# A change to a kernel

A Trainium2 kernel in raw Bass. Each change is traced through the code before it is run; then its result is given, and at the end why.

## The inputs

The reference program's inputs, by name, type and shape:

~~~text
x: float32 [32, 64, 128]
ctx_1024: float32 [32, 1601, 128]
mask_BxS2_bk0: bool [32, 1601]
L0_xattn_ln_x_g: float32 [128]
L0_xattn_ln_x_b: float32 [128]
L0_xattn_ln_l_g: float32 [128]
L0_xattn_ln_l_b: float32 [128]
L0_xattn_Wq: float32 [128, 1024]
L0_xattn_Wkv: float32 [128, 2048]
L0_xattn_Wout: float32 [1024, 128]
L0_xattn_ln_o_g: float32 [128]
L0_xattn_ln_o_b: float32 [128]
L0_attn_Wq: float32 [128, 128]
L0_attn_bq: float32 [128]
L0_attn_Wk: float32 [128, 128]
L0_attn_bk: float32 [128]
L0_attn_Wv: float32 [128, 128]
L0_attn_bv: float32 [128]
L0_attn_Wo: float32 [128, 128]
L0_attn_bo: float32 [128]
L0_attn_slopes: float32 [16]
L0_ffn_clip_x: float32 [1]
L0_ffn_clip_down: float32 [1]
L0_ffn_w_gate: float32 [352, 128]
L0_ffn_w_up: float32 [352, 128]
L0_ffn_w_down: float32 [128, 352]
~~~

## The kernel

This version passes the check below. Parts that the changes do not touch are left out, as marked.

~~~python
from contextlib import ExitStack
import numpy as np
import concourse.bass as bass
from concourse import mybir
F32 = mybir.dt.float32
F16 = mybir.dt.float16
BF16 = mybir.dt.bfloat16
U8 = mybir.dt.uint8
I32 = mybir.dt.int32
ALU = mybir.AluOpType
ACT = mybir.ActivationFunctionType
AX = mybir.AxisListType
B, M, N, D, H, E = 32, 64, 1601, 128, 16, 64
HQ = H * M
PAIRS = B // 2
P = 128
# ... lines 17 to 19 left out
SRING = 2
EPS = 1e-5
AH, AE = 16, 8
# ... lines 23 to 27 left out
NEG16, NEG32 = -60000.0, -1e30
LATE = dict(scales=4, round=[5, 6], awT=8, fwT=[9, 10], fwdT=11, wdrow=12)
class Plan:
    def __init__(self, first, at):
        self.FIRST, self.KEYS = first, N - first
        self.FULL = self.KEYS // P
        self.TAIL = self.KEYS - self.FULL * P
        self.CH = self.FULL + 1
        self.TILES = self.CH + 1
        self.PAIRED = self.TAIL <= 64
        self.CTX_DMAS = 3 if self.PAIRED else 2
        self.LAT = 1 if self.PAIRED else 2
        self.steps = []
# ... lines 41 to 52 stand in the diff
    def rows(self, t):
        tile, half = self.steps[t]
# ... lines 55 to 78 stand in the diff
            a_wq, a_bq, a_wk, a_bk, a_wv, a_bv, a_wo, a_bo, slopes, clip_x, clip_d, w_gate, w_up, w_down, out):
    es = ExitStack()
    with es:
        sb = lambda name, shape, dt: es.enter_context(nc.sbuf_tensor(name, shape, dt))
# ... lines 83 to 114 left out
        s_ident = es.enter_context(nc.semaphore("ident"))
# ... lines 116 to 128 left out
        s_jobs_made = es.enter_context(nc.semaphore("jobs_made"))
        s_jobs_taken = es.enter_context(nc.semaphore("jobs_taken"))
# ... lines 131 to 134 left out
        s_lat_stored = es.enter_context(nc.semaphore("lat_stored"))
# ... lines 136 to 138 left out
        s_lt_ready = es.enter_context(nc.semaphore("lt_ready"))
        s_mask32_ready = es.enter_context(nc.semaphore("mask32_ready"))
# ... lines 141 to 147 stand in the diff
        s_moments_a = es.enter_context(nc.semaphore("moments_a"))
        s_moments_b = es.enter_context(nc.semaphore("moments_b"))
# ... lines 150 to 158 left out
        s_qk_hi = es.enter_context(nc.semaphore("qk_hi"))
# ... lines 160 to 190 left out
        s_xhat_ready = es.enter_context(nc.semaphore("xhat_ready"))
        s_xmax_row = es.enter_context(nc.semaphore("xmax_row"))
        s_xmax_one = es.enter_context(nc.semaphore("xmax_one"))
        s_xmax_ready = es.enter_context(nc.semaphore("xmax_ready"))
# ... lines 195 to 200 stand in the diff
        lnT_dram = nc.dram_tensor("lnT_dram", [2, D, TOK], F16).ap()
        ltT_dram = nc.dram_tensor("ltT_dram", [2, D, TOK], F16).ap()
        lt_dram = nc.dram_tensor("lt_dram", [TOK, 2, D], F16).ap()
        den_dram = nc.dram_tensor("den_dram", [2, HQ], F32).ap()
        raw = sb("raw", [P, 2, WHOLE.CH, D], F32)
        xt_h = sb("xt_h", [P, 2, WHOLE.CH, D], F16)
        xt_l = sb("xt_l", [P, 2, WHOLE.CH, D], F16)
        xtT_h = sb("xtT_h", [P, 2, WHOLE.CH * P], F16)
        xtT_l = sb("xtT_l", [P, 2, WHOLE.CH * P], F16)
        qkc_h = sb("qkc_h", [P, 2, HQ], F16)
        qkc_l = sb("qkc_l", [P, 2, HQ], F16)
        qkl_h = sb("qkl_h", [P, HQ], F16)
        qkl_l = sb("qkl_l", [P, HQ], F16)
# ... lines 214 to 217 left out
        maskbias = sb("maskbias", [P, 2, WHOLE.CH], F32)
# ... lines 219 to 236 left out
        def words(at, *shape):
            n = int(np.prod(shape))
            v = arena[:, at:at + n]
            if len(shape) == 2:
                v = v.rearrange("p (a b) -> p a b", a=shape[0])
            if len(shape) == 3:
                v = v.rearrange("p (a b c) -> p a b c", a=shape[0], b=shape[1])
            return v
        wq_sb, wkv_sb = words(0, 1024), words(1024, 2048)
        wqT = words(3072, 8, D)
        wkF = [words(4096, 8, D), words(5120, 8, D)]
        wvF = [words(6144, 8, D), words(7168, 8, D)]
        fold_map = words(8192, 4, D)
        wout_sb = words(10240, 8, D)
        lat = words(11264, PAIRS, D)
        lt_hi = words(13312, 1024).bitcast(F16).rearrange("p (a b) -> p a b", a=PAIRS)
        lt_lo = xtT_l[:, :, :].rearrange("p a b -> p (a b)")[:, 0:2048].rearrange("p (a b) -> p a b", a=PAIRS)
        lnT32 = xtT_h[:, :, :].rearrange("p a b -> p (a b)").bitcast(F32)[:, 0:1024].rearrange("p (a b) -> p a b", a=2)
        mask32 = p32[0:B, :, :].rearrange("p a b -> p (a b)")[:, 0:N + M]
        mask8 = qkl_l[:, :].bitcast(U8)[0:B, 0:N]
        fw = words(10240, 768).rearrange("p (g c n) -> p g c n", g=2, c=3)
        aw = words(11008, 4, D)
        fwd = words(11520, FF)
        diag = words(11872, D)
        lnT_all = x2_all[:, :, :].rearrange("p a b -> p (a b)").bitcast(F16).rearrange("p (a b) -> p a b", a=2)
        ltT_all = xf_all[:, :, :].rearrange("p a b -> p (a b)").bitcast(F16).rearrange("p (a b) -> p a b", a=2)
        u_c = words(0, HQ)
# ... lines 264 to 276 left out
        ident = sb("ident", [P, P], F32)
        ident16 = sb("ident16", [P, P], F16)
        identb = sb("identb", [P, P], BF16)
        ones = sb("ones", [P, P], F32)
# ... lines 281 to 286 left out
        cols = {k: sb(f"col_{k}", [P, 1], F32) for k in ("gx", "bx", "gl", "bl", "bq", "bk")}
        slope_row = sb("slope_row", [P, AH], F32)
        clip_row = sb("clip_row", [P, 2], F32)
        dist = sb("dist", [P, M], F32)
# ... lines 291 to 298 stand in the diff
        rcol = sb("rcol", [P, 8], F32)
        fold_col = sb("fold_col", [P, 3], F32)
# ... lines 301 to 330 left out
        bank = [es.enter_context(nc.psum_tensor(f"bank{k}", [P, 512], F32)) for k in range(8)]
        ubank, sbank, jbank, abank = bank[0:2], bank[2:4], bank[4:6], bank[6:8]
# ... lines 333 to 347 left out
        def heads_of(t, k):
            cl, hg = divmod(k, 4)
# ... lines 350 to 375 left out
        def _(sp):
            def load_ctx(plan, b, par):
                mid = plan.FIRST + plan.FULL * P
                sp.dma_start(raw[:, par, 0:plan.FULL, :], ctx[bass.ds(b, 1), plan.FIRST:mid, :].rearrange("o (p c) d -> (o p) c d", c=plan.FULL)).then_inc(s_ctx_loaded[par], 16)
                for half in range(2 if plan.PAIRED else 1):
                    sp.dma_start(raw[M * half:M * half + plan.TAIL, par, plan.FULL, :], ctx[bass.ds(b, 1), mid:N, :].rearrange("o p d -> (o p) d")).then_inc(s_ctx_loaded[par], 16)
            def load_queries(n):
                sp.dma_start(lnT[:, :, :], lnT_dram[:, :, bass.ds(n * M, M)].rearrange("s d q -> d s q")).then_inc(s_lnT_loaded, 16)
            def load_latents(n, par):
                cols_of = bass.ds(n * M, M)
                sp.dma_start(ltT[:, par, :, :], ltT_dram[:, :, cols_of].rearrange("s d q -> d s q")).then_inc(s_lat_loaded, 16)
# ... lines 387 to 393 stand in the diff
                sp.dma_start(qkc_h[127:128, par, :], mT[:, :]).then_inc(s_shift_loaded, 16)
# ... lines 395 to 408 left out
            def load_x(p):
                if happened(p):
                    sp.wait_ge(s_x1_ready, p)
                sp.dma_start(xpair[:, :], x[bass.ds(p * 2, 2), :, :].rearrange("b q d -> (b q) d")).then_inc(s_x_loaded, 16)
# ... lines 413 to 423 left out
            def attention(plan):
# ... lines 425 to 429 left out
                sp.dma_start(lt_dram[:, 1, :].rearrange("(a p) d -> p a d", p=P), lt_lo).then_inc(s_lat_stored, 16)
# ... lines 431 to 440 left out
                sp.wait_ge(s_jobs_made, plan.JOB_Q + 4)
# ... lines 442 to 451 left out
                def body(i, since, last):
                    for k in range(2):
# ... lines 454 to 458 left out
                        if not last:
                            sp.wait_ge(s_xt_lo_ready, b + 1)
# ... lines 461 to 463 left out
                        if not last:
                            sp.wait_ge(s_jobs_made, (b + 1) * plan.JOBS + plan.JOB_Q + 4)
# ... lines 466 to 491 left out
        def _(pool):
# ... lines 493 to 496 left out
            g.memset(ident[:, :], 0.0).then_inc(s_pool_c, 1)
# ... lines 498 to 510 left out
            g.memset(epsrow[:, :], EPS)
# ... lines 512 to 521 stand in the diff
                pool.wait_ge(s_lat_moments, r + 1)
                g.tensor_tensor(sve[:, :], smv[:, :, 1], epsrow[:, :], ALU.add).then_inc(s_lat_ve, 1)
                pool.wait_ge(s_lat_ve, r + 1)
# ... lines 525 to 531 stand in the diff
                    g.tensor_tensor(ve[:, 0:CH], mv[:, 0:CH, 1], epsrow[:, 0:CH], ALU.add).then_inc(s_ctx_ve, 1)
# ... lines 533 to 549 stand in the diff
                gg, r, slot = (i * 2 + k) * plan.STEPS + t, plan.rows(t), slot_of(plan, k, t)
                pool.wait_ge(s_probs_hi_ready, gg + 1)
                g.tensor_tensor(p_l[0:r, slot, :], p32[0:r, slot, :], p_h[0:r, slot, :], ALU.subtract).then_inc(s_probs_lo_pool, 1)
            def tail(plan, p, s):
                at = plan.at
                if s in (at["P0"], at["P1"]):
                    r = (at["P0"], at["P1"]).index(s)
                    pool.wait_ge(s_moments_a, p * 2 + r + 1)
                    g.tensor_tensor(sve[:, r:r + 1], smv[:, r:r + 1, 1], epsrow[:, 0:1], ALU.add).then_inc(s_ve_a, 1)
                    pool.wait_ge(s_ve_a, p * 2 + r + 1)
                    g.tensor_tensor(srs[:, r:r + 1], sve[:, r:r + 1], nhalf[:, 0:1], ALU.pow).then_inc(s_rstd_a, 1)
                if s in at["KEXP"]:
# ... lines 562 to 565 left out
                    g.tensor_tensor(kexp[:, k, :, :], kT[:, k * M:k * M + M].unsqueeze(1).to_broadcast([P, AH, M]),
                                    blockmask[:, :].unsqueeze(2).to_broadcast([P, AH, M]), ALU.mult).then_inc(s_kexp_ready, 1)
                if s == at["P2"]:
                    pool.wait_ge(s_moments_b, p + 1)
                    g.tensor_tensor(sve[:, 2:3], smv[:, 2:3, 1], epsrow[:, 0:1], ALU.add).then_inc(s_ve_b, 1)
                    pool.wait_ge(s_ve_b, p + 1)
# ... lines 572 to 584 stand in the diff
                with pool.Fori(2, PAIRS - 1) as i:
                    body(i, 2, False)
                body(PAIRS - 1, 2, True)
# ... lines 588 to 594 left out
        def _(act):
# ... lines 596 to 601 left out
            a.activation(ident16[:, :], ident[:, :], ACT.Copy).then_inc(s_ident_cast, 1)
            a.activation(identb[:, :], ident[:, :], ACT.Copy).then_inc(s_ident_cast, 1)
            for kind, k in SETUP:
                bk = setup_bank(kind, k)
                if kind in ("wq", "wk", "wv"):
                    act.wait_ge(s_setup_made, setup_made(kind, k))
                    dst = wqT if kind == "wq" else (wkF if kind == "wk" else wvF)[k // 2]
                    a.activation(dst[:, 4 * (k % 2):4 * (k % 2) + 4, :].rearrange("p c d -> p (c d)"), bk[:, :], ACT.Copy,
                                 scale=E ** -0.5 if kind == "wq" else 1.0).then_inc(s_setup_act, 1)
                if kind == "lnT":
                    act.wait_ge(s_setup_dve, setup_done(kind, k)[1])
                    a.activation(lnT_all[:, 0, 512 * k:512 * k + 512], lnT32[:, k % 2, :], ACT.Copy).then_inc(s_lnT_ready, 1)
                if kind == "ltT":
                    act.wait_ge(s_setup_made, setup_made(kind, k))
                    a.activation(ltT_all[:, k // 2, 1024 * (k % 2):1024 * (k % 2) + 1024], bk[:, :].bitcast(F16), ACT.Copy).then_inc(s_setup_act, 1)
                if kind == "A":
                    act.wait_ge(s_setup_made, setup_made(kind, k))
                    a.activation(heads_of(a_h, k), by_head(bk), ACT.Copy).then_inc(s_a_hi, 1)
                if kind == "B":
                    act.wait_ge(s_setup_made, setup_made(kind, k))
                    a.activation(heads_of(b_w, k), by_head(bk), ACT.Copy).then_inc(s_setup_act, 1)
            def late_weights(s):
                if s == 1:
                    act.wait_ge(s_in_rows, 9 * 16)
                    a.activation(sig[:, :], clip_row[:, :], ACT.Exp, scale=-1.0).then_inc(s_sig_e, 1)
                if s == LATE["awT"]:
# ... lines 628 to 642 stand in the diff
                act.wait_ge(s_scores_ready, gg + 1)
                formed, count = rest_done(plan, b, t, RING)
                if happened(count):
                    act.wait_ge(formed, count)
                if t == plan.LAT:
                    act.wait_ge(s_maskbias_ready, b + 1)
                bias = zrow[0:r, :] if tile == 0 else maskbias[0:r, k, plan.chunk(tile):plan.chunk(tile) + 1]
                a.activation(p32[0:r, slot, :], sbank[t % SRING][0:r, :], ACT.Exp, bias=bias).then_inc(s_probs_ready, 1)
            def heads(plan, i, k, t):
# ... lines 652 to 655 left out
                a.activation(p_h[0:r, slot, :], p32[0:r, slot, :], ACT.Copy).then_inc(s_probs_hi_ready, 1)
            def copy_context_part(plan, b, h):
                act.wait_ge(s_values_done, b * plan.STEPS + plan.STEPS - 1 + h)
                if happened(b):
                    act.wait_ge(s_un_ready, b)
                a.activation(u_c[:, HALF * h:HALF * h + HALF], ubank[h][:, :], ACT.Copy).then_inc(s_uc_copied, 1)
            def copy_latents_part(plan, b, k, h):
                act.wait_ge(s_values_done, b * plan.STEPS + min(h + 1, plan.LAT))
                if happened(b - 1):
                    act.wait_ge(s_un_ready, b - 1)
                a.activation(u_l[:, k, HALF * h:HALF * h + HALF], ubank[h][:, :], ACT.Copy).then_inc(s_ul_copied, 1)
            def tail(plan, p, s):
                at = plan.at
                if s == at["XHT_OUT"]:
                    act.wait_ge(s_attn_a, p * 3 + 2)
                    a.activation(xhT[:, :], abank[0][:, 0:P], ACT.Copy).then_inc(s_xhT_ready, 1)
                if s == at["QKV_OUT"]:
# ... lines 673 to 676 left out
                    a.activation(kT[:, :], abank[0][:, P:2 * P], ACT.Identity, bias=cols["bk"][:, :]).then_inc(s_qk_ready, 1)
# ... lines 678 to 681 left out
                if s in at["PT_OUT"]:
                    m = at["PT_OUT"].index(s)
                    act.wait_ge(s_attn_b, p * 7 + 3 + m)
                    a.activation(pT[:, 4 * m:4 * m + 4, :].rearrange("p h q -> p (h q)"), abank[1][:, :], ACT.Copy).then_inc(s_pT_ready, 1)
                if s == at["CXT_OUT"]:
                    act.wait_ge(s_attn_b, p * 7 + 6)
                    a.activation(cxT[:, :], abank[1][:, 0:P], ACT.Copy).then_inc(s_cxT_ready, 1)
# ... lines 689 to 740 left out
        def _(pe):
# ... lines 742 to 745 left out
            for q, (kind, k) in enumerate(SETUP):
                bk = setup_bank(kind, k)
# ... lines 748 to 764 left out
                if kind == "mask":
                    pe.wait_ge(s_mask32_ready, 1)
                    mid = k.FIRST + k.FULL * P
                    for c in range(k.CH):
                        n = P if c < k.FULL or k.PAIRED else k.TAIL
                        src = mask32[:, k.FIRST + c:mid:k.FULL] if c < k.FULL else mask32[:, mid:mid + n]
# ... lines 771 to 779 left out
                if kind in ("A", "B"):
                    cl, hg = divmod(k, 4)
# ... lines 782 to 795 left out
            def late_weights(s):
# ... lines 797 to 814 left out
                if s == LATE["wdrow"]:
                    pe.wait_ge(s_late_dve, 2)
                    pe.wait_ge(s_diag_ready, 1)
                    mm(abank[0][:, 0:D], ones[:, :], diag, start=True, stop=True).then_inc(s_late_made, 1)
            def job(plan, n, par, j):
                bk, JOBS = jbank[j % 2], plan.JOBS
# ... lines 821 to 847 stand in the diff
                        pe.wait_ge(s_jobs_taken, n * JOBS + plan.JOB_MAX)
                        pe.wait_ge(s_lat_loaded, 48 * n + 48)
                    col = slice(hq_tile * P, hq_tile * P + P)
                    if part < plan.PARTS - 1:
                        op = mm(bk[:, :], qkc_h[:, par, col], xtT_h[:, par, 512 * part:512 * part + 512], start=True, stop=True)
                    else:
                        rest = plan.KEYS - 512 * part
                        mm(bk[:, 0:rest], qkc_h[:, par, col], xtT_h[:, par, 512 * part:plan.KEYS], start=True, stop=True)
                        op = mm(bk[:, rest:rest + M], qkl_h[:, col], ltT[:, par, 0, :], start=True, stop=True)
                else:
                    pe.wait_ge(s_negm_ready, n + 1)
                    op = nc.tensor.transpose(bk[0:8, 0:P], negm[:, :], ident[:, :])
# ... lines 860 to 875 stand in the diff
                b = i * 2 + k
                gg, (tile, half) = b * plan.STEPS + t, plan.steps[t]
                bk = sbank[t % SRING]
                if t == 0:
                    pe.wait_ge(s_jobs_taken, b * plan.JOBS + plan.JOBS)
# ... lines 881 to 901 left out
            def values(plan, b, k, t):
# ... lines 903 to 907 left out
                if tile == 0 and happened(2 * b - 1 + max(halves)):
# ... lines 909 to 915 stand in the diff
                v_h, v_l = (lt[:, k, 0, :], lt[:, k, 1, :]) if tile == 0 else (xt_h[:, k, c, :], xt_l[:, k, c, :])
                for bk, at in parts:
                    mm(bk[:, :], v_h[at, :], p_h[at, slot, :], start=tile < 2, stop=False)
                for bk, at in parts:
                    mm(bk[:, :], v_l[at, :], p_h[at, slot, :], start=False, stop=False)
# ... lines 921 to 923 left out
            def tail(plan, p, s):
                at = plan.at
                if s in at["PROJ"]:
# ... lines 927 to 932 left out
                    for m in range(share * q, share * q + share):
                        cl, h = divmod(m, H)
# ... lines 935 to 937 left out
                if s == at["XHT"]:
                    pe.wait_ge(s_xh_ready, p + 1)
                    nc.tensor.transpose(abank[0][:, 0:P], xh[:, :], ident[:, :]).then_inc(s_attn_a, 1)
# ... lines 941 to 948 left out
                if s in at["SC"]:
                    hf = at["SC"].index(s)
# ... lines 951 to 1046 left out
        def _(dve):
# ... lines 1048 to 1070 left out
            v.tensor_reduce(early[0:B, 0:1], mask32[:, 0:WINDOW.FIRST], AX.X, ALU.max).then_inc(s_early_max, 1)
# ... lines 1072 to 1089 left out
            v.memset(lt_lo[:, :, 127:128], 0.0).then_inc(s_setup_dve, 1)
            for k in range(8):
                dve.wait_ge(s_setup_made, setup_made("A", k))
                dve.wait_ge(s_a_hi, k + 1)
                v.tensor_tensor(heads_of(a_l, k), by_head(setup_bank("A", k)), heads_of(a_h, k), ALU.subtract).then_inc(s_setup_dve, 1)
# ... lines 1095 to 1099 left out
            v.tensor_tensor(lt_lo[:, :, 0:127], lat[:, :, 0:127], lt_hi[:, :, 0:127], ALU.subtract).then_inc(s_lt_ready, 1)
            for kind, k in SETUP:
                bk = setup_bank(kind, k)
                if kind == "lnT":
# ... lines 1104 to 1106 left out
                    v.tensor_scalar(lnT32[:, k % 2, :], bk[:, :], cols["gl"][:, :], cols["bl"][:, :], ALU.mult, ALU.add).then_inc(s_setup_dve, 1)
                    dve.wait_ge(s_lnT_ready, 2 * k + 1)
                    op = v.tensor_tensor(lnT_all[:, 1, 512 * k:512 * k + 512], lnT32[:, k % 2, :], lnT_all[:, 0, 512 * k:512 * k + 512], ALU.subtract)
                    op.then_inc(s_lnT_ready, 1)
                if kind == "mask":
# ... lines 1112 to 1118 stand in the diff
            def round8(dst, src, inv, rws, tmp):
                link(v.tensor_scalar(tmp, src, inv, MAGIC, ALU.mult, ALU.add))
                link(v.tensor_scalar(tmp, tmp, MAGIC, QMAX, ALU.subtract, ALU.min))
                return v.tensor_scalar(dst, tmp, -QMAX - 1.0, None, ALU.max)
            def late_weights(s):
# ... lines 1124 to 1144 left out
                if s in LATE["round"]:
# ... lines 1146 to 1148 left out
                    if gu == 1:
                        round8(fwdq[:, :], fwd, fwd_s[:, 1:2], P, fwd).then_inc(s_fwq_ready, 1)
                        v.tensor_scalar(diag, ident[:, :], fwd_s[:, 0:1], None, ALU.mult).then_inc(s_diag_ready, 1)
# ... lines 1152 to 1157 left out
                    v.tensor_copy(fwdT[:, 0:2, :].rearrange("p c d -> p (c d)"), abank[1][:, :].bitcast(BF16)[:, 0:2 * P])
                    v.tensor_copy(fwdT[0:96, 2, :], abank[1][0:96, :].bitcast(BF16)[:, 2 * P:3 * P]).then_inc(s_late_dve, 1)
# ... lines 1160 to 1169 stand in the diff
                    for c in range(*at["STATS"][t]):
                        v.bn_stats(st[:, c, :], raw[:, par, c, :])
                if t == at["AGGR"]:
                    dve.drain()
                    for c in range(CH):
                        op = v.bn_aggr(mv[:, c, :], st[:, c, :])
                    op.then_inc(s_ctx_moments, 1)
                if t == at["XHAT"]:
                    dve.wait_ge(s_ctx_rstd, n + 1)
# ... lines 1179 to 1184 stand in the diff
                    v.tensor_copy(xt_h[:, par, 0:CH, 0:127], raw[:, par, 0:CH, 0:127]).then_inc(s_xt_hi_ready, 1)
                for j in plan.query_jobs(t):
                    dve.wait_ge(s_jobs_made, n * JOBS + plan.JOB_Q + j + 1)
# ... lines 1188 to 1196 stand in the diff
                    hq_tile, part = divmod(j - plan.JOB_MAX, plan.PARTS)
# ... lines 1198 to 1211 stand in the diff
                        dve.wait_ge(s_shift_loaded, 48 * n)
                    v.tensor_copy(mT[:, :], jbank[plan.JOB_MT % 2][0:8, 0:P]).then_inc(s_jobs_taken, 1)
            def ctx_count(plan, n, par):
                return (n - par) * 8 * plan.CTX_DMAS + 16 * plan.CTX_DMAS
            def rest(plan, i, k, t):
                if t in plan.at["DVE_LO"]:
                    gg, r, slot = (i * 2 + k) * plan.STEPS + t, plan.rows(t), slot_of(plan, k, t)
                    dve.wait_ge(s_probs_hi_ready, gg + 1)
                    v.tensor_tensor(p_l[0:r, slot, :], p32[0:r, slot, :], p_h[0:r, slot, :], ALU.subtract).then_inc(s_probs_lo_dve, 1)
            def normalise(plan, b, par, t, pair):
                if t == plan.at["RDEN"]:
# ... lines 1223 to 1225 left out
                    v.tensor_tensor(rcol[:, :], dcol[:, 0, :], dcol[:, 1, :], ALU.add).then_inc(s_dsum_ready, 1)
# ... lines 1227 to 1242 left out
            def tail(plan, p, s):
# ... lines 1244 to 1247 left out
                if s == at["X1"]:
# ... lines 1249 to 1251 left out
                    v.tensor_tensor(t1[:, :], t1[:, :], rows["go"][:, :], ALU.mult).then_inc(s_x1_link, 1)
                    dve.wait_ge(s_x1_link, 3 * p + 2)
                    v.tensor_tensor(t1[:, :], t1[:, :], rows["bo"][:, :], ALU.add).then_inc(s_x1_link, 1)
                    dve.wait_ge(s_x1_link, 3 * p + 3)
                    dve.wait_ge(s_x_loaded, 16 * p + 16)
                    v.tensor_tensor(x1[:, :], t1[:, :], xpair[:, :], ALU.add).then_inc(s_x1_ready, 1)
# ... lines 1258 to 1263 left out
                if s == at["VBLK"]:
                    v.tensor_tensor(x1b[:, :], x1[:, :], rows["abo"][:, :], ALU.add)
                    dve.wait_ge(s_qk_ready, p + 1)
                    for half in range(2):
                        rws = slice(64 * half, 64 * half + 64)
                        for k in range(2):
                            src = abank[0][rws, (2 + k) * P:(3 + k) * P].rearrange("p (a b e) -> p a b e", b=2, e=AE)[:, :, half, :]
                            bias = rows["abv"][rws, :].rearrange("p (a b e) -> p a b e", b=2, e=AE)[:, :, half, :]
                            op = v.tensor_tensor(vblk[rws, k, :, 9 * half:9 * half + AE], src, bias, ALU.add)
                    op.then_inc(s_vblk_ready, 1)
                if s in at["ALIBI"]:
                    hf = at["ALIBI"].index(s)
                    dve.wait_ge(s_attn_b, p * 7 + 1 + hf)
                    v.scalar_tensor_tensor(tsc[:, 8 * hf:8 * hf + 8, :], abank[1][:, :].rearrange("p (h k) -> p h k", k=M), AE ** -0.5,
                                           alibi[:, 8 * hf:8 * hf + 8, :], ALU.mult, ALU.add).then_inc(s_self_scores, 1)
                    if hf == 1:
# ... lines 1280 to 1282 left out
                        v.tensor_tensor(tsc[:, :, :], tsc[:, :, :], smax[:, :].unsqueeze(2).to_broadcast([P, AH, M]), ALU.subtract).then_inc(s_tsc_shifted, 1)
                if s == at["CX"]:
                    dve.wait_ge(s_attn_b, p * 7 + 5)
                    src = abank[1][:, 0:8 * 18].rearrange("p (a b e) -> p a b e", b=2, e=AE + 1)
                    v.reciprocal(sden[:, :, :].unsqueeze(3), src[:, :, :, AE:AE + 1]).then_inc(s_sden_ready, 1)
                    dve.wait_ge(s_sden_ready, p + 1)
                    v.tensor_tensor(cx[:, :].rearrange("p (a b e) -> p a b e", b=2, e=AE), src[:, :, :, 0:AE],
                                    sden[:, :, :].unsqueeze(3).to_broadcast([P, 8, 2, AE]), ALU.mult).then_inc(s_cx_ready, 1)
                if s == at["X2"]:
                    dve.wait_ge(s_attn_b, p * 7 + 7)
                    v.tensor_tensor(x2[:, :], abank[1][:, 0:D], x1b[:, :], ALU.add).then_inc(s_x2_ready, 1)
                    dve.wait_ge(s_x2_ready, p + 1)
                    moments(x2[:, :], 2).then_inc(s_moments_b, 1)
                if s == at["XF"]:
                    v.tensor_copy(x2_all[:, bass.ds(p, 1), :].rearrange("p o d -> p (o d)"), x2[:, :])
                    xf = xf_all[:, bass.ds(p, 1), :].rearrange("p o d -> p (o d)")
                    dve.wait_ge(s_rstd_b, p + 1)
                    centred(xf, x2[:, :], 2).then_inc(s_xf_ready, 1)
                    dve.wait_ge(s_xf_ready, p + 1)
# ... lines 1302 to 1308 stand in the diff
                        b = i * 2 + k
# ... lines 1310 to 1315 stand in the diff
                            normalise(plan, b - 1, 1, t, i - 1)
# ... lines 1317 to 1334 left out
            dve.wait_ge(s_pair_done, PAIRS)
# ... lines 1336 to 1345 left out
            v.tensor_scalar(sgu[:, :, :], fw_s[:, :, :], fst[:, 2:3], None, ALU.mult).then_inc(s_sgu_ready, 1)
            dve.wait_ge(s_sgu_ready, 1)
            for m in range(12):
# ... lines 1349 to 1353 left out
                v.scalar_tensor_tensor(h, bank[5 + m % 3][0:r, :], sgu[0:r, 1, c:c + 1], sil[0:r, m % 2, :], ALU.mult, ALU.mult).then_inc(s_h_ready, 1)
# ... lines 1355 to 1392 left out
~~~

## The check

Each version is built for the chip and then run in the instruction-level simulator with its race detector on. The run must end, and the outputs must be finite and agree with the reference within bounds. A version can fail by a data race, a semaphore race, a deadlock, NaN or inf, wrong values, a read of memory that it has not written, or a refusal by the build. The simulator fills memory that was never written with NaN and refuses most reads of bytes that still belong to an earlier tile.

## Change 1, to the kernel above

~~~diff
--- before.py
+++ after.py
@@ -41,12 +41,11 @@
         for tile in range(self.TILES):
             self.steps += [(tile, None)] if self.PAIRED and tile < 2 else [(tile, 0), (tile, 1)]
         self.STEPS = len(self.steps)
-        self.GROUPS = -(-self.CH // 8)
+        self.GROUPS = -(-self.CH // 4)
         self.PARTS = self.KEYS // 512 + 1
-        self.JOB_Q, self.JOB_THI = 0, 4
-        self.JOB_MAX = self.JOB_THI + self.GROUPS
-        self.JOB_TLO = self.JOB_MAX + 8 * self.PARTS
-        self.JOB_MT = self.JOB_TLO + self.GROUPS
+        self.JOB_T, self.JOB_Q = 0, self.GROUPS
+        self.JOB_MAX = self.JOB_Q + 4
+        self.JOB_MT = self.JOB_MAX + 8 * self.PARTS
         self.JOBS = self.JOB_MT + 1
         self.at = at
         self.POOL_LO = [t for t in range(self.STEPS) if t not in at["DVE_LO"]]
@@ -55,24 +54,26 @@
         return P if half is None or tile > 1 else (M, self.TAIL)[tile]
     def chunk(self, tile):
         return self.CH - 1 if tile == 1 else tile - 2
+    def row_jobs(self, t):
+        return [m for m, step in enumerate(self.at["T"]) if step == t]
     def query_jobs(self, t):
         return [j for j, step in enumerate(self.at["Q"]) if step == t]
     def max_jobs(self, t):
         j0 = self.JOB_MAX + sum(u for w, u in self.at["MAX"].items() if w < t)
         return range(j0, j0 + self.at["MAX"].get(t, 0))
 WHOLE = Plan(0, dict(
-    STATS={0: (0, 5), 1: (5, 9), 2: (9, 13)}, AGGR=3, RSTD=4, XHAT=6, MASK=7,
-    XLO={8: (0, 3), 9: (3, 6), 10: (6, 9), 11: (9, 11), 12: (11, 13)}, ONES=13,
-    Q=[2, 3, 4, 5], THI=8, THI_OUT=9, MAX={**{t: 3 for t in range(11, 21)}, 21: 2}, TLO=22, MT=24,
+    STATS={14: (0, 5), 15: (5, 9), 16: (9, 13)}, AGGR=17, RSTD=18, XHAT=20, MASK=21,
+    T=[0, 1, 2, 3], Q=[4, 5, 6, 7], XT=8, XLO={9: (0, 3), 10: (3, 6), 11: (6, 9), 12: (9, 11), 13: (11, 13)},
+    MAX={**{t: 3 for t in range(11, 21)}, 21: 2}, MT=23,
     DVE_LO=[4, 5, 6, 7], RDEN=8, UN=12,
     PROJ=[14, 15, 16, 17], M0=19, P0=19, X1=21, M1=22, P1=23, XH=24, XHT=25, XHT_OUT=26, QKV=27, QKV_OUT=28,
     VBLK=29, KEXP=[30, 31], SC=[34, 36], ALIBI=[35, 37], EXP=40, PT=[41, 43], PT_OUT=[42, 44],
     PV=45, CX=47, CXT=48, CXT_OUT=49, WO=50, X2=51, P2=51, XF=53))
 WINDOW = Plan(N - 448, dict(
-    STATS={0: (0, 4)}, AGGR=0, RSTD=0, XHAT=1, MASK=1, XLO={2: (0, 4)}, ONES=3,
-    Q=[0, 0, 1, 1], THI=2, THI_OUT=2, MAX={3: 3, 4: 3, 5: 2}, TLO=5, MT=5,
+    STATS={4: (0, 4)}, AGGR=4, RSTD=5, XHAT=6, MASK=6,
+    T=[0], Q=[0, 1, 1, 2], XT=2, XLO={3: (0, 4)}, MAX={2: 1, 3: 2, 4: 2, 5: 3}, MT=5,
     DVE_LO=[1, 7], RDEN=3, UN=6,
-    PROJ=[7, 8], M0=9, P0=10, X1=11, M1=11, P1=12, XH=13, XHT=14, XHT_OUT=14, QKV=15, QKV_OUT=15,
+    PROJ=[8, 9], M0=10, P0=10, X1=11, M1=11, P1=12, XH=13, XHT=14, XHT_OUT=14, QKV=15, QKV_OUT=15,
     VBLK=16, KEXP=[16, 17], SC=[18, 20], ALIBI=[19, 21], EXP=22, PT=[23, 24], PT_OUT=[23, 24],
     PV=25, CX=26, CXT=27, CXT_OUT=27, WO=28, X2=29, P2=30, XF=31))
 def program(nc, x, ctx, mask, lnx_g, lnx_b, lnl_g, lnl_b, wq, wkv, wout, lno_g, lno_b,
@@ -141,7 +142,6 @@
         s_mask_col = es.enter_context(nc.semaphore("mask_col"))
         s_maskbias_ready = es.enter_context(nc.semaphore("maskbias_ready"))
         s_negm_ready = es.enter_context(nc.semaphore("negm_ready"))
-        s_ones_col = es.enter_context(nc.semaphore("ones_col"))
         s_out_stored = es.enter_context(nc.semaphore("out_stored"))
         s_pT_ready = es.enter_context(nc.semaphore("pT_ready"))
         s_pair_done = es.enter_context(nc.semaphore("pair_done"))
@@ -195,6 +195,7 @@
         s_xqT_ready = es.enter_context(nc.semaphore("xqT_ready"))
         s_xq_ready = es.enter_context(nc.semaphore("xq_ready"))
         s_xt_hi_ready = es.enter_context(nc.semaphore("xt_hi_ready"))
+        s_xtT_hi = es.enter_context(nc.semaphore("xtT_hi"))
         s_xt_lo_ready = es.enter_context(nc.semaphore("xt_lo_ready"))
         s_y_ready = es.enter_context(nc.semaphore("y_ready"))
         s_ctx_loaded = [es.enter_context(nc.semaphore(f"ctx_loaded{k}")) for k in range(2)]
@@ -291,8 +292,8 @@
         alibi = sb("alibi", [P, AH, M], F32)
         blockmask = sb("blockmask", [P, AH], F32)
         bmask_tmp = sb("bmask_tmp", [P, AH], F32)
-        maskT16 = {p: sb(f"maskT16_{p.KEYS}", [P, B, p.CH], F16) for p in (WHOLE, WINDOW)}
-        maskT32 = {p: sb(f"maskT32_{p.KEYS}", [P, B, p.CH], F32) for p in (WHOLE, WINDOW)}
+        mask_row = {p: sb(f"mask_row_{p.KEYS}", [P, B, p.CH], F32) for p in (WHOLE, WINDOW)}
+        mask_bias = {p: sb(f"mask_bias_{p.KEYS}", [P, B, p.CH], F32) for p in (WHOLE, WINDOW)}
         early = sb("early", [P, 2], F32)
         early_flag = sb("early_flag", [P, 1], I32)
         dcol = sb("dcol", [P, 2, 8], F32)
@@ -387,7 +388,7 @@
                 for half in range(2):
                     sp.dma_start(lt[M * half:M * half + M, par, :, :], lt_dram[cols_of, :, :]).then_inc(s_lat_loaded, 16)
             def load_rows(plan, n, par):
-                sp.wait_ge(s_jobs_made, n * plan.JOBS + plan.JOB_TLO)
+                sp.wait_ge(s_jobs_made, n * plan.JOBS + plan.JOB_MT)
                 sp.dma_start(xtT_h[127:128, par, 0:plan.CH * P], onesrow[:, 0:plan.CH * P]).then_inc(s_shift_loaded, 16)
                 sp.wait_ge(s_jobs_taken, n * plan.JOBS + plan.JOBS)
                 sp.dma_start(mrow[0:1, :], mT[:, :]).then_inc(s_shift_loaded, 16)
@@ -512,10 +513,11 @@
             g.memset(magic[:, :], MAGIC)
             g.memset(onesrow[:, :], 1.0)
             g.memset(xt_l[:, :, :, 127:128], 0.0)
+            g.memset(xt_h[:, :, :, 127:128], 1.0)
             g.memset(vblk[:, :, :, :], 0.0).then_inc(s_pool_c, 1)
             for plan in (WHOLE, WINDOW):
-                g.memset(maskT16[plan][:, :, :], 0.0)
-                g.memset(maskT32[plan][:, :, :], 0.0)
+                g.memset(mask_row[plan][:, :, :], 0.0)
+                g.memset(mask_bias[plan][:, :, :], 0.0)
             g.memset(hmax[:, :], 0.0).then_inc(s_consts, 1)
             pool.wait_ge(s_consts, 1)
             for r in range(2):
@@ -525,7 +527,7 @@
                 g.tensor_tensor(srs[:, :], sve[:, :], nhalf[:, :], ALU.pow).then_inc(s_lat_rstd, 1)
             masked, count = setup_done("mask", WHOLE)
             pool.wait_ge(masked, count)
-            def prep(plan, n, par, t):
+            def ahead(plan, n, par, t):
                 at, CH = plan.at, plan.CH
                 if t == at["RSTD"]:
                     pool.wait_ge(s_ctx_moments, n + 1)
@@ -533,17 +535,18 @@
                     pool.wait_ge(s_ctx_ve, n + 1)
                     g.tensor_tensor(rstd[:, 0:CH], ve[:, 0:CH], nhalf[:, 0:CH], ALU.pow).then_inc(s_ctx_rstd, 1)
                 if t == at["MASK"]:
-                    pool.wait_ge(s_xt_hi_ready, n + 1)
-                    g.tensor_copy(xt_h[:, par, 0:CH, 127:128], maskT16[plan][:, bass.ds(n, 1), :].rearrange("p o c -> p c o")).then_inc(s_mask_col, 1)
-                    g.tensor_copy(maskbias[:, par, 0:CH], maskT32[plan][:, bass.ds(n, 1), :].rearrange("p o c -> p (o c)")).then_inc(s_maskbias_ready, 1)
+                    pool.wait_ge(s_xhat_ready, n + 1)
+                    g.tensor_copy(raw[:, par, 0:CH, 127:128], mask_row[plan][:, bass.ds(n, 1), :].rearrange("p o c -> p c o")).then_inc(s_mask_col, 1)
+            def prep(plan, n, par, t):
+                at, CH = plan.at, plan.CH
+                if t == at["XT"]:
+                    g.tensor_copy(maskbias[:, par, 0:CH], mask_bias[plan][:, bass.ds(n, 1), :].rearrange("p o c -> p (o c)")).then_inc(s_maskbias_ready, 1)
                 if t in at["XLO"]:
                     c0, c1 = at["XLO"][t]
+                    pool.wait_ge(s_xt_hi_ready, n + 1)
                     op = g.tensor_tensor(xt_l[:, par, c0:c1, 0:127], raw[:, par, c0:c1, 0:127], xt_h[:, par, c0:c1, 0:127], ALU.subtract)
                     if c1 == CH:
                         op.then_inc(s_xt_lo_ready, 1)
-                if t == at["ONES"]:
-                    pool.wait_ge(s_jobs_made, n * plan.JOBS + plan.JOB_THI + plan.GROUPS)
-                    g.tensor_tensor(xt_h[:, par, 0:CH, 127], ones[:, 0:CH], ones[:, 0:CH], ALU.mult).then_inc(s_ones_col, 1)
             def rest(plan, i, k, t):
                 if t in plan.at["DVE_LO"]:
                     return
@@ -572,13 +575,18 @@
                     g.tensor_tensor(srs[:, 2:3], sve[:, 2:3], nhalf[:, 0:1], ALU.pow).then_inc(s_rstd_b, 1)
             def attention(plan):
                 for t in range(plan.STEPS):
+                    ahead(plan, 0, 0, t)
+                for t in range(plan.STEPS):
                     prep(plan, 0, 0, t)
+                    ahead(plan, 1, 1, t)
                 def body(i, since, last):
                     for s in range(2 * plan.STEPS):
                         k, t = divmod(s, plan.STEPS)
                         rest(plan, i, k, t)
                         if not (last and k == 1):
                             prep(plan, i * 2 + k + 1, 1 - k, t)
+                        if not last:
+                            ahead(plan, i * 2 + k + 2, k, t)
                         background(plan, i, since, s, tail)
                 body(0, 0, False)
                 body(1, 1, False)
@@ -628,15 +636,20 @@
                     act.wait_ge(s_late_made, 1)
                     a.activation(awT[:, :, :].rearrange("p k d -> p (k d)"), abank[0][:, :], ACT.Copy).then_inc(s_late_act, 1)
             def prep(plan, n, par, t):
+                for m in plan.row_jobs(t):
+                    j = plan.JOB_T + m
+                    act.wait_ge(s_jobs_made, n * plan.JOBS + j + 1)
+                    width = min(4, plan.CH - 4 * m) * P
+                    a.activation(xtT_h[:, par, 512 * m:512 * m + width], jbank[j % 2][:, 0:width], ACT.Copy).then_inc(s_xtT_hi, 1)
                 for j in plan.query_jobs(t):
                     act.wait_ge(s_jobs_made, n * plan.JOBS + plan.JOB_Q + j + 1)
                     col = slice(HALF * (j % 2), HALF * (j % 2) + HALF)
                     if j < 2:
-                        a.activation(qkc_h[:, par, col], jbank[j % 2][:, :], ACT.Identity, bias=ident[:, 127:128]).then_inc(s_qk_hi, 1)
+                        a.activation(qkc_h[:, par, col], jbank[(plan.JOB_Q + j) % 2][:, :], ACT.Identity, bias=ident[:, 127:128]).then_inc(s_qk_hi, 1)
                     else:
                         if j == 2 and happened(n):
                             act.wait_ge(s_scores_ready, (n - 1) * plan.STEPS + plan.LAT)
-                        a.activation(qkl_h[:, col], jbank[j % 2][:, :], ACT.Copy).then_inc(s_qk_hi, 1)
+                        a.activation(qkl_h[:, col], jbank[(plan.JOB_Q + j) % 2][:, :], ACT.Copy).then_inc(s_qk_hi, 1)
             def probs(plan, i, k, t):
                 b = i * 2 + k
                 gg, tile, r, slot = b * plan.STEPS + t, plan.steps[t][0], plan.rows(t), slot_of(plan, k, t)
@@ -821,27 +834,21 @@
                 before = n * JOBS if j == 0 else n * JOBS + j - 1
                 if happened(before):
                     pe.wait_ge(s_jobs_taken, before)
-                if j < plan.JOB_THI:
+                if j < plan.JOB_Q:
                     if j == 0:
+                        pe.wait_ge(s_mask_col, n + 1)
+                    for c in range(4 * j, min(4 * j + 4, plan.CH)):
+                        op = nc.tensor.transpose(bk[:, (c - 4 * j) * P:(c - 4 * j) * P + P], raw[:, par, c, :], ident[:, :])
+                elif j < plan.JOB_MAX:
+                    if j == plan.JOB_Q:
                         pe.wait_ge(s_lnT_loaded, 16 * n + 16)
-                    cl, hf = divmod(j, 2)
+                    cl, hf = divmod(j - plan.JOB_Q, 2)
                     for h in range(8):
                         col, hh = slice(h * M, h * M + M), 8 * hf + h
                         mm(bk[:, col], a_h[:, cl, hh, :], lnT[:, 0, :], start=True, stop=False)
                         mm(bk[:, col], a_h[:, cl, hh, :], lnT[:, 1, :], start=False, stop=False)
                         op = mm(bk[:, col], a_l[:, cl, hh, :], lnT[:, 0, :], start=False, stop=True)
-                elif j < plan.JOB_MAX or plan.JOB_TLO <= j < plan.JOB_MT:
-                    hi = j < plan.JOB_MAX
-                    if hi:
-                        pe.wait_ge(s_xt_hi_ready, n + 1)
-                        pe.wait_ge(s_mask_col, n + 1)
-                    else:
-                        pe.wait_ge(s_xt_lo_ready, n + 1)
-                    src = xt_h if hi else xt_l
-                    c0 = 8 * ((j - plan.JOB_THI) if hi else (j - plan.JOB_TLO))
-                    for c in range(c0, min(c0 + 8, plan.CH)):
-                        op = nc.tensor.transpose(bk[:, :].bitcast(F16)[:, (c - c0) * P:(c - c0) * P + P], src[:, par, c, :], ident16[:, :])
-                elif j < plan.JOB_TLO:
+                elif j < plan.JOB_MT:
                     hq_tile, part = divmod(j - plan.JOB_MAX, plan.PARTS)
                     if j == plan.JOB_MAX:
                         pe.wait_ge(s_qk_hi, 4 * n + 4)
@@ -860,16 +867,12 @@
                 op.then_inc(s_jobs_made, 1)
             def prep(plan, n, par, t):
                 at = plan.at
+                for m in plan.row_jobs(t):
+                    job(plan, n, par, plan.JOB_T + m)
                 for j in plan.query_jobs(t):
                     job(plan, n, par, plan.JOB_Q + j)
-                if t == at["THI"]:
-                    for m in range(plan.GROUPS):
-                        job(plan, n, par, plan.JOB_THI + m)
                 for j in plan.max_jobs(t):
                     job(plan, n, par, j)
-                if t == at["TLO"]:
-                    for m in range(plan.GROUPS):
-                        job(plan, n, par, plan.JOB_TLO + m)
                 if t == at["MT"]:
                     job(plan, n, par, plan.JOB_MT)
             def scores(plan, i, k, t):
@@ -909,7 +912,7 @@
                     pe.wait_ge(s_uc_copied, 2 * b - 1 + max(halves))
                 if tile == 1:
                     pe.wait_ge(s_ul_copied, 2 * b + max(halves) + 1)
-                    pe.wait_ge(s_ones_col, b + 1)
+                    pe.wait_ge(s_xt_lo_ready, b + 1)
                 r = M if half is None else plan.rows(t)
                 parts = [(ubank[hf], slice(r * hf, r * hf + r) if half is None else slice(0, r)) for hf in halves]
                 c = plan.chunk(tile)
@@ -1112,7 +1115,7 @@
                     dve.wait_ge(s_setup_made, setup_made(kind, k))
                     view = lambda r, c0, c1: bk[0:r, c0 * B:c1 * B].rearrange("p (c b) -> p b c", b=B)
                     tail = P if k.PAIRED else k.TAIL
-                    for dst, neg in ((maskT16[k], NEG16), (maskT32[k], NEG32)):
+                    for dst, neg in ((mask_row[k], NEG16), (mask_bias[k], NEG32)):
                         v.tensor_scalar(dst[:, :, 0:k.FULL], view(P, 0, k.FULL), 1.0, -neg, ALU.subtract, ALU.mult)
                         op = v.tensor_scalar(dst[0:tail, :, k.FULL:k.CH], view(tail, k.FULL, k.CH), 1.0, -neg, ALU.subtract, ALU.mult)
                     op.then_inc(s_setup_dve, 1)
@@ -1160,10 +1163,10 @@
                 if s == LATE["wdrow"]:
                     dve.wait_ge(s_late_made, 5)
                     v.tensor_copy(wdrow[:, :], abank[0][:, 0:D]).then_inc(s_late_dve, 1)
-            def prep(plan, n, par, t):
-                at, CH, JOBS = plan.at, plan.CH, plan.JOBS
+            def ahead(plan, n, par, t):
+                at, CH = plan.at, plan.CH
                 if t in at["STATS"]:
-                    if t == 0:
+                    if t == min(at["STATS"]):
                         dve.wait_ge(s_ctx_loaded[par], ctx_count(plan, n, par))
                         if happened(n):
                             dve.wait_ge(s_ctx_rstd, n)
@@ -1179,6 +1182,14 @@
                     for c in range(CH):
                         op = v.tensor_scalar(raw[:, par, c, :], raw[:, par, c, :], mv[:, c, 0:1], rstd[:, c:c + 1], ALU.subtract, ALU.mult)
                     op.then_inc(s_xhat_ready, 1)
+            def prep(plan, n, par, t):
+                at, CH, JOBS = plan.at, plan.CH, plan.JOBS
+                for m in plan.row_jobs(t):
+                    j, width = plan.JOB_T + m, min(4, CH - 4 * m) * P
+                    dve.wait_ge(s_jobs_made, n * JOBS + j + 1)
+                    dve.wait_ge(s_xtT_hi, n * plan.GROUPS + m + 1)
+                    v.tensor_tensor(xtT_l[:, par, 512 * m:512 * m + width], jbank[j % 2][:, 0:width], xtT_h[:, par, 512 * m:512 * m + width], ALU.subtract).then_inc(s_jobs_taken, 1)
+                if t == at["XT"]:
                     dve.wait_ge(s_xhat_ready, n + 1)
                     if happened((n - 1) * plan.STEPS):
                         dve.wait_ge(s_values_done, (n - 1) * plan.STEPS)
@@ -1188,9 +1199,9 @@
                     dve.wait_ge(s_qk_hi, 4 * n + j + 1)
                     col = slice(HALF * (j % 2), HALF * (j % 2) + HALF)
                     if j < 2:
-                        op = v.scalar_tensor_tensor(qkc_l[:, par, col], jbank[j % 2][:, :], ident[:, 127:128], qkc_h[:, par, col], ALU.add, ALU.subtract)
+                        op = v.scalar_tensor_tensor(qkc_l[:, par, col], jbank[(plan.JOB_Q + j) % 2][:, :], ident[:, 127:128], qkc_h[:, par, col], ALU.add, ALU.subtract)
                     else:
-                        op = v.tensor_tensor(qkl_l[:, col], jbank[j % 2][:, :], qkl_h[:, col], ALU.subtract)
+                        op = v.tensor_tensor(qkl_l[:, col], jbank[(plan.JOB_Q + j) % 2][:, :], qkl_h[:, col], ALU.subtract)
                     op.then_inc(s_jobs_taken, 1)
                 for j in plan.max_jobs(t):
                     dve.wait_ge(s_jobs_made, n * JOBS + j + 1)
@@ -1198,14 +1209,8 @@
                     width = 512 if part < plan.PARTS - 1 else plan.KEYS - 512 * part + M
                     v.tensor_reduce(mx[:, hq_tile, part:part + 1], jbank[j % 2][:, 0:width], AX.X, ALU.max).then_inc(s_jobs_taken, 1)
                 if t == max(at["MAX"]):
-                    dve.wait_ge(s_jobs_taken, n * JOBS + plan.JOB_TLO)
+                    dve.wait_ge(s_jobs_taken, n * JOBS + plan.JOB_MT)
                     v.tensor_reduce(negm[:, :], mx[:, :, 0:plan.PARTS], AX.X, ALU.max, negate=True).then_inc(s_negm_ready, 1)
-                if t in (at["THI_OUT"], at["TLO"]):
-                    dst, j0 = (xtT_h, plan.JOB_THI) if t == at["THI_OUT"] else (xtT_l, plan.JOB_TLO)
-                    for m in range(plan.GROUPS):
-                        dve.wait_ge(s_jobs_made, n * JOBS + j0 + m + 1)
-                        n_of = min(8, CH - 8 * m) * P
-                        v.tensor_copy(dst[:, par, 8 * m * P:8 * m * P + n_of], jbank[(j0 + m) % 2][:, :].bitcast(F16)[:, 0:n_of]).then_inc(s_jobs_taken, 1)
                 if t == at["MT"]:
                     dve.wait_ge(s_jobs_made, n * JOBS + plan.JOB_MT + 1)
                     if happened(48 * n):
@@ -1302,7 +1307,10 @@
                     v.tensor_reduce(amax[:, bass.ds(p, 1)], xf, AX.X, ALU.max, apply_absolute_value=True).then_inc(s_pair_done, 1)
             def attention(plan):
                 for t in range(plan.STEPS):
+                    ahead(plan, 0, 0, t)
+                for t in range(plan.STEPS):
                     prep(plan, 0, 0, t)
+                    ahead(plan, 1, 1, t)
                 def body(i, since, last):
                     for s in range(2 * plan.STEPS):
                         k, t = divmod(s, plan.STEPS)
@@ -1310,6 +1318,8 @@
                         rest(plan, i, k, t)
                         if not (last and k == 1):
                             prep(plan, b + 1, 1 - k, t)
+                        if not last:
+                            ahead(plan, b + 2, k, t)
                         if k == 1:
                             normalise(plan, b - 1, 0, t, i)
                         elif since:
~~~

### Trace

1. Hunks in order.
- Plan: GROUPS counts groups of 4; job order becomes T, Q, MAX, MT; THI and TLO go.
- Schedules: STATS to XHAT move one batch earlier; WINDOW's PROJ, M0 and P0 move.
- Semaphores: s_ones_col goes, s_xtT_hi comes.
- mask_row and mask_bias are both F32 (maskT16 was F16).
- load_rows waits for JOB_MT.
- Pool: xt_h column 127 is set to 1.0 once; `ahead` is split off; the mask goes into raw column 127; maskbias is copied at XT.
- ACT: copies T banks to xtT_h; Q banks are renumbered.
- PE: fp32 transposes of raw; values wait for s_xt_lo_ready.
- DVE: `ahead`, T subtraction into xtT_l, XT copy, Q banks; THI/TLO copies go.

2. Counts. WHOLE: KEYS 1601, FULL 12, TAIL 65, CH 13, STEPS 28, GROUPS 4, PARTS 4. JOB_Q=4, JOB_MAX=8, JOB_MT=40, JOBS=41. MAX gives 10·3+2=32=8·4. WINDOW: KEYS 448, CH 4, STEPS 8, GROUPS 1, PARTS 1. JOB_Q=1, JOB_MAX=5, JOB_MT=13, JOBS=14, and MAX gives 1+2+2+3=8. Each job has one DVE increment of s_jobs_taken, so the totals agree.

3. Are the banks right? PE writes jbank[j%2] with absolute j. In WINDOW the first Q job is j=1, bank 1; ACT and DVE use `jbank[(plan.JOB_Q + j) % 2]`, bank 1. T uses j%2 in all three. Between batches, job 0 waits for n*JOBS taken; otherwise job j waits for j-1 taken, which covers job j-2. A T bank is read by ACT, then by DVE after `dve.wait_ge(s_xtT_hi, n * plan.GROUPS + m + 1)`, and is released only by DVE. No two engines meet in a bank.

4. Are the transposes legal? raw and ident are F32; the output is 128 F32 columns, and four fill 512. For m=3 in WHOLE one chunk fills columns 1536..1663 of a 1664-column row. The mask value -60000 is 1875·32, exact in fp16, so its low part is 0. The pad rows of chunk 12 were read by bn_stats before as well; their initialisation lies in left-out lines, while mask_row is zeroed by a memset.

5. raw reuse. SP waits `s_xt_lo_ready, b + 1`; the load that follows is left out. XLO waits for s_xt_hi_ready, which the DVE XT copy raises at t=8 (WINDOW 2), after the DVE T operations that waited on s_jobs_made. So all transposes of that batch are complete before the low copy ends. Raw column 127 is written after `pool.wait_ge(s_xhat_ready, n + 1)`, and PE waits for s_mask_col. Ordered.

6. maskbias is now copied at XT with no wait. Can it overwrite what ACT reads for batch n-2? In body n-1 Pool first runs rest at t=0 (not in DVE_LO for either plan), waiting s_probs_hi_ready to (n-1)·STEPS+1. ACT is in order, so every Exp of batch n-2 is past. XT is 8 or 2, later. That rest wait closes it.

7. st, mv, ve, rstd are single. For batch n DVE waits `s_ctx_rstd, n` at min(STATS); Pool writes rstd after s_ctx_moments n+1, which follows XHAT of n-1 on DVE. Safe. The last non-last body reaches batch 2·14+1+2=31, so no batch is skipped or exceeded.

8. Does `ahead` deadlock? In body b, DVE stats of b+2 wait for a load whose printed gate is xt_lo of b, finished in body b-1. WINDOW runs AGGR at 4, RSTD at 5, XHAT and MASK at 6, and PE needs mask_col at the next t=0. In the prologue stats of batch 1 come at t=14, before MT at 23. Where SP issues load_ctx(1) is left out, so a stall there cannot be shown.

9. xt_h column 127 is written once, and the XT copy covers only 0:127. The later Pool increment of s_xt_lo_ready orders it before values at tile 1. xtT_h and xtT_l of batch n-2 are free, since PE issues T(n) after those scores and, by the Trainium skill's TensorE page, matmuls complete in order.

10. Aliases in setup. lnT32 lies in xtT_h. The DVE subtractions reading it precede XHAT on DVE, then s_xhat_ready, s_mask_col and s_jobs_made lead to the ACT write. Ordered. lt_lo is `xtT_l[...][:, 0:2048]`, so it covers all of par 0 (1664 elements) and 384 of par 1. SP reads it by `sp.dma_start(lt_dram[:, 1, :]..., lt_lo).then_inc(s_lat_stored, 16)`.

11. What orders that DMA read before the new write to xtT_l? Formerly xtT_l was written in TLO, after MAX. The first MAX job waits `s_lat_loaded, 48 * n + 48`, and the loads behind it read lt_dram, which needs the store. Now the first write is at t=0 of prep(0): `v.tensor_tensor(xtT_l[:, par, 512 * m:512 * m + width], ...)`, columns 0:512 of par 0, inside lt_lo. Its waits are s_jobs_made 1 and s_xtT_hi 1. Backward these lead to s_mask_col 1, s_xhat_ready 1, s_ctx_rstd, s_ctx_moments and s_ctx_loaded[0]. None of the printed links holds s_lat_stored or s_lat_loaded.

12. Could issue order supply it? load_ctx is on the same SP queue, but the Trainium skill's DMA page says completion is not FIFO per issuing engine and only a completion semaphore orders. It would close only if SP waited for s_lat_stored before issuing load_ctx(0); lines 425-429 and 431-440 are left out. The printed path leaves a DMA read and a DVE write of the same bytes unordered.

13. Space: the masks grow by 832+256=1088 bytes per partition; the total cannot be formed.

14. Weighing: job numbering, banks and the `ahead` pipeline hold. The fault met first is step 11's: T jobs moved ahead of the wait that protected lt_lo inside xtT_l. The forecast is a data race between the lt_lo store and the first xtT_l subtraction; the reservation is the unseen SP order, which might close it.

Verdict before the run: it fails with a data race (chance of passing: 37 in 100).

### Result

The version failed with a data race.

~~~text
RaceCondition: Single-core race (core 0)
WRITE(xtT_l) without proper synchronization with prior op READ(xtT_l) that updates lat_stored to 32, but this WRITE only waited on lat_stored >= 0. The prior op is SDMA packets on HWDGE queue of SP (qSPDynamicHW) engines 0,1,2,3,4,5,6,7,8,9,10,11,12,13,14,15 (#19 on engine 0).
Prior Instruction I-86 :  SP DMACopy out=[dt.float16@lt_dram_set+128:[[256, 128], [32768, 16], [1, 128]]] in=[dt.float16@xtT_l_set:[[3328, 128], [128, 16], [1, 128]]] queue=qSPDynamicHW mode=Copy oob_is_err=True cce_op=AluOpType.bypass single_packet=False ant_dge_precooked=True  update:S[lat_stored]+=16
Current Instruction I-11897 : DVE TensorTensor wait:S[xtT_hi]>=1 out=[dt.float16@xtT_l_set:[[3328, 128], [1, 512]]] in=[dt.float32@bank4_set:[[512, 128], [1, 512]], dt.float16@xtT_h_set:[[3328, 128], [1, 512]]] op=AluOpType.subtract  update:S[jobs_taken]++1
~~~

## Trying a fix

Steps 11 and 12 found it: I-86 is the SP store of `lt_lo` that raises lat_stored to 32; I-11897, DVE's first T subtraction, waits only xtT_hi 1. DVE needs a completion behind the store; `s_lnT_loaded` likely follows it and, unlike a bare 32, guesses no store total.

~~~diff
--- before.py
+++ after.py
@@ -1189,4 +1189,6 @@
                     dve.wait_ge(s_jobs_made, n * JOBS + j + 1)
                     dve.wait_ge(s_xtT_hi, n * plan.GROUPS + m + 1)
+                    if m == 0 and not happened(n):
+                        dve.wait_ge(s_lnT_loaded, 16)
                     v.tensor_tensor(xtT_l[:, par, 512 * m:512 * m + width], jbank[j % 2][:, 0:width], xtT_h[:, par, 512 * m:512 * m + width], ALU.subtract).then_inc(s_jobs_taken, 1)
                 if t == at["XT"]:
~~~

Before its first write to `xtT_l`, DVE now waits for the load of queries 0. That load cannot depend on T jobs in the old order, so a deadlock is unlikely, and the load of queries 1 stands behind JOB_Q + 4, after this wait. The reservation is whether SP awaits the `lt_lo` store before that load; the lines are left out. A later hidden fault is the other risk. Closure seems likelier than not. Chance of passing: 68 in 100.

The patched version passed the check.

The run shows, without a chip run, that `s_lnT_loaded` at 16 orders the store's read of `xtT_l` before DVE's write. Whether SP awaits the store, or the query load only follows it on the same rings, stands in left-out lines, as does the place of the load of queries 1. The race is cured with more order than needed: batch 0's first T subtraction cannot overlap the query load. The words "its first write to `xtT_l`" overlook the setup writes through `lt_lo`.

## Why change 1 failed

The deciding rule is the one on the Trainium skill's DMA page: the full completion count shows that a DMA has finished with its bytes, and having been issued earlier does not. The completion of a later DMA also shows that the earlier reads on its rings are done; the first T subtraction was ordered after the store's read by neither.

Before the change, the TLO copies were the first writes to `xtT_l` after setup, and they came after the MAX jobs. The first MAX job waits `pe.wait_ge(s_lat_loaded, 48 * n + 48)`. Two of the three latent loads that it counts read `lt_dram`, so they likely followed the store; the SP lines that would show it are left out. A chip could store overwritten latents (not run).

The trace in hindsight. The forecast before the first run was right, and step 11 decided it.

Step 1 has one false item: "WINDOW's PROJ, M0 and P0 move". PROJ goes from [7, 8] to [8, 9] and M0 from 9 to 10, but P0 is 10 on both sides. Nothing rests on it.

Steps 8, 11 and 12 leaned on left-out SP lines. The message's "lat_stored >= 0" settles the doubt of step 12: no SP wait carried the store's completion to this write. The "only if" of step 12 is too strict: the completion of a later load on all of the store's rings would also have shown that its read was done, and the reported race shows that no such order reached this write either. As for the `load_ctx(1)` doubt of step 8, the message does not settle it, but the patched version ran to its end, so no stall arose there in that run.

To carry over. When a change moves a write of a buffer earlier, find every view that shares its bytes, DMA sources included, and check that the new write is ordered after each earlier use. For the read of a DMA that SP or ACT issued, the waits before a compute engine's write must lead back, directly or through other engines, to its full completion count or to those of later DMAs on all of its rings that may read the bytes being written.
